# A change to a kernel

A Trainium2 kernel in raw Bass. Each change is traced through the code before it is run; then its result is given, and at the end why.

## The inputs

From the reference program:

~~~python
kernel_name = 'mk_vit_tower_d1_tok_img768_r4_4915f4'
~~~

The reference program's inputs, by name, type and shape:

~~~text
x: float32 [4, 3, 64, 64]
L0_tok_W0: float32 [64, 48]
L0_tok_b0: float32 [64]
L0_tok_W1: float32 [64, 192]
L0_tok_b1: float32 [64]
L0_tok_W2: float32 [64, 768]
L0_tok_b2: float32 [64]
L0_tok_Wf: float32 [192, 192]
L0_tok_bf: float32 [192]
L0_tok_idx0: int32 [4096]
L0_tok_idx1: int32 [1024]
L0_tok_idx2: int32 [256]
L0_attn_W_qkv: float32 [2304, 192]
L0_attn_W_out: float32 [192, 768]
L0_ffn_Wr: float32 [192, 8]
L0_ffn_w1: float32 [8, 192, 768]
L0_ffn_w3: float32 [8, 192, 768]
L0_ffn_w2: float32 [8, 768, 192]
L0_ffn_s1: float32 [192, 768]
L0_ffn_s3: float32 [192, 768]
L0_ffn_s2: float32 [768, 192]
~~~

## The kernel

This version passes the check below. Parts that the changes do not touch are left out, as marked.

~~~python
from contextlib import ExitStack
import numpy as np
import concourse.bass as bass
from concourse import mybir
ALU = mybir.AluOpType
ACT = mybir.ActivationFunctionType
AX = mybir.AxisListType
F32 = mybir.dt.float32
F32R = mybir.dt.float32r
I32 = mybir.dt.int32
P = 128
B = 4
CH = 3
GP = 16
EMB = 64
N1, C1 = 1024, 12
N2, C2 = 256, 48
X12 = 8 * B * C1 + 2 * B * C2
TOK = 256
N = B * TOK
NT = N // P
D = 192
KC = 2
TAIL = D - P
DW = P + 2 * TAIL
PLANES = 3
HEADS = 12
DH = 64
INNER = HEADS * DH
PAIRS = HEADS // 2
LOGIT_GAIN = 8.0
EXPERTS = 8
FF = 768
FM = FF // P
CAP = 320
CT = (P, P, CAP - 2 * P)
SLOTS = EXPERTS * CAP
DROPPED = 8192.0
SHARED_CHUNK = 512
RSQRT_START = float(0x5F3759DF)
RW = DW + 2
INIT_ROWS = 5
TRASH = N
LN_EPS = 1e-5
W13 = 2 * FF
def vit_tower(nc, ins, out):
    with ExitStack() as ctx:
        def sem(name):
            return ctx.enter_context(nc.semaphore(name))
        def sb(name, shape, dt=F32, where=ctx):
            return where.enter_context(nc.sbuf_tensor(name, shape, dt))
        slots_in = nc.dram_tensor("slots_in", [SLOTS, RW], F32, kind="Internal").ap()
        bank = ctx.enter_context(nc.psum_tensor("bank", [P, 8, 512], F32))
# ... lines 54 to 83 left out
        tok = ExitStack()
        idx0 = sb("idx0_s", [P, 2 * GP], I32, tok)
        idx12 = sb("idx12_s", [P, N1 + N2], I32, tok)
        patch_no = sb("patch_no", [P, 8 + 2], F32, tok)
# ... lines 88 to 91 left out
        x1p = sb("x1p", [B * C1, N1], F32, tok)
        g0 = sb("g0", [P, 2, GP, B * CH], F32, tok)
        s0 = sb("s0", [P, 2, B, GP * CH], F32, tok)
        s1g = sb("s1g", [P, B, 96], F32, tok)
        s2g = sb("s2g", [P, B, 96], F32, tok)
        w0t = sb("w0t", [GP * CH, EMB], F32, tok)
        w1t = sb("w1t", [96, 2, EMB], F32, tok)
        w2t = sb("w2t", [96, 8, EMB], F32, tok)
# ... lines 100 to 102 left out
        wft = sb("wft", [P, 2, D], F32, tok)
        x0t = sb("x0t", [GP * CH, 2, B, P], F32, tok)
        x1t = sb("x1t", [96, 2, B, 64], F32, tok)
        x2t = sb("x2t", [96, 8, B, 16], F32, tok)
# ... lines 107 to 149 left out
        idx12_in, x12_in = sem("idx12_in"), sem("x12_in")
        g0_in = [sem("g0_in_half0"), sem("g0_in_half1")]
        raw_in = [sem("raw_in_0"), sem("raw_in_1")]
        w2e_in = [sem("w2e_in_0"), sem("w2e_in_1")]
# ... lines 154 to 168 left out
        tok_copied = sem("tok_copied")
        fused = sem("fused")
        h_in = sem("h_in")
        wq_split = sem("wq_split")
        early_zeroed = sem("early_zeroed")
        xn_ready = sem("xn_ready")
# ... lines 175 to 179 left out
        k_ready = sem("k_ready")
        vproj_done = sem("vproj_done")
        v_ready = sem("v_ready")
        scores_done = sem("scores_done")
        max_ready = sem("max_ready")
        exp_done = sem("exp_done")
        norm_done = sem("norm_done")
        pt_done = sem("pt_done")
        pt_ready = sem("pt_ready")
        pv_done = sem("pv_done")
        o_ready = sem("o_ready")
        oproj_done = sem("oproj_done")
        resid_done = sem("resid_done")
        pool_hi = sem("pool_hi")
        pool_lo = sem("pool_lo")
        reg_waited = sem("reg_waited")
        raw_split = sem("raw_split")
        xn2_ready = sem("xn2_ready")
        xs1_ready = sem("xs1_ready")
        x2t_done = sem("x2t_done")
        x2_hi_ready = sem("x2_hi_ready")
        x2_lo_ready = sem("x2_lo_ready")
        wr_split = sem("wr_split")
        logits_done = sem("logits_done")
        lsh_ready = sem("lsh_ready")
        ex_ready = sem("ex_ready")
        topk_ready = sem("topk_ready")
        late_zeroed = sem("late_zeroed")
        sct_done = sem("sct_done")
        sct_copied = sem("sct_copied")
        sc_lo_ready = sem("sc_lo_ready")
        rank_rows = sem("rank_rows")
        rank_read = sem("rank_read")
        slot_ready = sem("slot_ready")
        gu_done = sem("gu_done")
        gate_ready = sem("gate_ready")
        hid_ready = sem("hid_ready")
        xdt_done = sem("xdt_done")
        xd_hi_ready = sem("xd_hi_ready")
        xd_lo_ready = sem("xd_lo_ready")
        ye_done = sem("ye_done")
        ye_copied = sem("ye_copied")
        ys_done = sem("ys_done")
        ys_read = sem("ys_read")
        onehot = we[:].rearrange("p a c n -> p (a c n)")
        STEPS = ["t2", "o2", "i2_0", "i2_1", "t1", "o1", "t0_0", "a_0", "t0_1", "a_1"]
        STEP = {s: i + 1 for i, s in enumerate(STEPS)}
        NPRE = 6
        X2_BANK = (6, 7, 6, 1)
        MSTEPS = [(c, m) for c in range(N // SHARED_CHUNK) for m in range(FM)]
        GROUPS = [(k, g) for k in range(2) for g in range(NT // 4)]
        block = ctx.enter_context(nc.Block())
        @block.sync
        def _(sp):
            sp.dma_start(idx0[:], ins["idx0"]).then_inc(idx_in, 16)
            sp.dma_start(idx12[:], ins["idx12"].broadcast_to((P, N1 + N2))).then_inc(idx12_in, 16)
            sp.dma_start(patch_no[:], ins["patch_no"]).then_inc(idx12_in, 16)
            sp.dma_start(x12[:], ins["x12"]).then_inc(x12_in, 16)
            raw_qkv = raw[:].rearrange("p a c -> p (a c)")[:, 0:KC * 3 * INNER]
            for dst, src in ((ident, "ident"), (w2t, "w2t"), (w1t, "w1t"), (w0t, "w0t"), (i1m, "i1m"), (i2m, "i2m"),
                             (bcat, "bcat"), (wft, "wft"), (tri, "tri"), (iota8, "iota8"), (token_no, "token_no"),
                             (trash_no, "trash_no")):
                sp.dma_start(dst[:], ins[src]).then_inc(consts_in, 16)
            sp.dma_start(wr_raw[:], ins["wr"]).then_inc(wr_in, 16)
            sp.dma_start(raw_qkv, ins["wqkv"]).then_inc(wqkv_in, 16)
            sp.dma_start(wo[:], ins["wo"]).then_inc(wo_in, 16)
            sp.dma_start(w2s[:], ins["w2"][EXPERTS]).then_inc(w2s_in, 16)
            for e in range(2):
                sp.dma_start(w2e[:, e], ins["w2"][e]).then_inc(w2e_in[e], 16)
            sp.wait_ge(empty_ready, 2)
            rows = slots_in.rearrange("(q p r) d -> q p (r d)", p=P, r=INIT_ROWS)
            for q in range(SLOTS // (P * INIT_ROWS)):
                sp.dma_start(rows[q], empty[:].rearrange("p r d -> p (r d)")).then_inc(slots_empty, 16)
            sp.dma_start(out[TRASH:TRASH + CAP].rearrange("(p r) d -> p r d", r=INIT_ROWS),
                         empty[0:CAP // INIT_ROWS, :, 0:D]).then_inc(out_base, 16)
            sp.wait_ge(wq_split, 2)
            sp.dma_start(raw[:, 0], ins["w13"][EXPERTS]).then_inc(raw_in[0], 16)
            sp.dma_start(raw[:, 1], ins["w13"][0]).then_inc(raw_in[1], 16)
            sp.wait_ge(raw_split, 1)
            sp.dma_start(raw[:, 0], ins["w13"][1]).then_inc(raw_in[0], 16)
            sp.wait_ge(scattered, 16 * 2 * NT)
            def load_slots(e, par):
                full = slots_in[bass.ds(e * CAP, 2 * P), :].rearrange("(t p) d -> p t d", p=P)
                sp.dma_start(xd[:, par, 0:2, :], full).then_inc(xd_in[par], 16)
                sp.dma_start(xd[0:CT[2], par, 2, :], slots_in[bass.ds(e * CAP + 2 * P, CT[2]), :]).then_inc(xd_in[par], 16)
            def load_up(e, par):
                sp.wait_ge(raw_split, e + 2)
                sp.dma_start(raw[:, 1 - par], ins["w13"][bass.ds(e + 2, 1)].rearrange("o p c -> (o p) c")).then_inc(raw_in[1 - par], 16)
            def load_down(e, par):
                sp.wait_ge(ye_done, 3 * e + 3)
                sp.dma_start(w2e[:, par], ins["w2"][bass.ds(e + 2, 1)].rearrange("o p m d -> (o p) m d")).then_inc(w2e_in[par], 16)
            load_slots(0, 0)
            load_slots(1, 1)
            for t in range(NT):
                sp.wait_ge(ys_read, t + 1)
                sp.dma_start(out[t * P:(t + 1) * P], h[:, t]).then_inc(out_base, 16)
            load_up(0, 0)
            sp.wait_ge(xd_lo_ready, 1)
            load_slots(2, 0)
            load_up(1, 1)
            load_down(0, 0)
            sp.wait_ge(xd_lo_ready, 2)
            load_slots(3, 1)
            with sp.Fori(1, EXPERTS // 2 - 1) as ee:
                for par in range(2):
                    e = 2 * ee + par
                    load_up(e, par)
                    load_down(e - 1, 1 - par)
                    sp.wait_ge(xd_lo_ready, e + 1)
                    load_slots(e + 2, par)
            load_down(EXPERTS - 3, 1)
        @block.gpsimd
        def _(pool):
            nc.gpsimd.memset(empty[:], 0.0).then_inc(empty_ready, 1)
            pool.wait_ge(idx_in, 16)
            for half in range(2):
                for g in range(GP):
                    c = half * GP + g
                    nc.gpsimd.indirect_dma_start(out=g0[:, half, g, :], out_offset=None, in_=ins["x0"],
                                                 in_offset=bass.IndirectOffsetOnAxis(ap=idx0[:, c:c + 1], axis=0)).then_inc(g0_in[half], 16)
            def split(n, dst):
                src = raw[:, n % 2]
                pool.wait_ge(raw_in[n % 2], 16 * (n // 2 + 1))
                nc.gpsimd.tensor_scalar(dst[:, 0:2].rearrange("p c n -> p (c n)"), src, 1.0, 0.0, ALU.mult, ALU.add).then_inc(pool_hi, 1)
                pool.wait_ge(pool_hi, n + 1)
                nc.gpsimd.tensor_tensor(dst[:, 2], src[:, 0:W13], dst[:, 0].bitcast(F32), ALU.subtract).then_inc(pool_lo, 1)
                pool.wait_ge(pool_lo, n + 1)
                nc.gpsimd.tensor_tensor(dst[TAIL:P, 1], src[TAIL:P, W13:2 * W13], dst[TAIL:P, 1].bitcast(F32), ALU.subtract).then_inc(raw_split, 1)
                pool.wait_ge(raw_split, n + 1)
            pool.wait_ge(g0_in[0], 16 * GP)
            pool.wait_ge(g0_in[1], 16 * GP)
            split(0, ws[:])
            pool.wait_ge(picked, 3)
# ... lines 313 to 327 left out
            def add_rows(e, par, before=None):
                if before is not None:
                    pool.wait_ge(added[1 - par], before)
                for s, rows in enumerate(CT):
                    pool.wait_ge(ye_copied, 3 * e + s + 1)
                    pool.sem_inc(reg_waited, 1)
                    nc.gpsimd.indirect_dma_start(out=out, out_offset=bass.IndirectOffsetOnAxis(ap=wn[0:rows, par, s, 1:2].bitcast(I32), axis=0),
                                                 in_=ye[0:rows, par, s, :], in_offset=None,
                                                 compute_op=ALU.add).then_inc(added[par], 16)
            def next_hi(e, par, landed):
                pool.wait_ge(raw_in[1 - par], 16 * landed)
                pool.wait_ge(gu_done, len(MSTEPS) + FM * e + FM)
                pool.sem_inc(reg_waited, 1)
                nc.gpsimd.tensor_scalar(we[:, par, 0:2].rearrange("p c n -> p (c n)"), raw[:, 1 - par], 1.0, 0.0, ALU.mult, ALU.add).then_inc(pool_hi, 1)
# ... lines 342 to 355 left out
        def _(pe):
            mm = nc.tensor.matmul
            def product(dst, w, x_hi, x_lo):
                mm(dst, w[:, 2], x_hi[:, 0], start=True, stop=False)
                mm(dst, w[:, 0], x_lo[:, 0], start=False, stop=False)
                mm(dst, w[:, 1], x_lo[:, 1], start=False, stop=False)
                mm(dst, w[:, 1], x_hi[:, 1], start=False, stop=False)
                return mm(dst, w[:, 0], x_hi[:, 0], start=False, stop=True)
            def product_by_token(dst, x_hi, x_lo, w):
                mm(dst, x_hi[:, 0], w[:, 2], start=True, stop=False)
                mm(dst, x_lo[:, 0], w[:, 0], start=False, stop=False)
                mm(dst, x_lo[:, 1], w[:, 1], start=False, stop=False)
                mm(dst, x_hi[:, 1], w[:, 1], start=False, stop=False)
                return mm(dst, x_hi[:, 0], w[:, 0], start=False, stop=True)
            pe.wait_ge(x12_split, 2)
            pe.wait_ge(picks, 1)
            for q in range(2):
                for i, part in enumerate((x12_lo, x12_hi)):
                    for k in range(2):
                        at = 8 * B * C1 + (k * B + 2 * q) * C2
                        t = mm(bank[0:2 * C2, 6, q * N2:(q + 1) * N2], part[:, at:at + 2 * C2], onehot[:, 8 * N1 + k * N2:8 * N1 + (k + 1) * N2],
                               start=(i == 0 and k == 0), stop=(i == 1 and k == 1))
            t.then_inc(picked, 1)
# ... lines 379 to 385 left out
            pe.wait_ge(grouped, 1)
            for b in range(B):
                t = nc.tensor.transpose(bank[0:96, 0, b * P:(b + 1) * P], s2g[:, b], ident[:])
            t.then_inc(pe_tok, 1)
            pe.wait_ge(tok_copied, STEP["t2"])
            for g in range(8):
                t = mm(bank[0:EMB, 2, 0:EMB], x2t[:, g].rearrange("p b t -> p (b t)"), w2t[:, g], start=(g == 0), stop=(g == 7))
            t.then_inc(pe_tok, 1)
            pe.wait_ge(tok_copied, STEP["o2"])
            for half in range(2):
                mm(bank[0:EMB, 6 + half, :], o2s[:], i2m[:, half], start=True, stop=True).then_inc(pe_tok, 1)
            pe.wait_ge(picks, 2)
            for half in range(2):
                for i, part in enumerate((x12_lo, x12_hi)):
                    for k in range(8):
                        t = mm(bank[0:B * C1, 4 + half, :], part[:, k * B * C1:(k + 1) * B * C1],
                               onehot[:, k * N1 + half * 512:k * N1 + (half + 1) * 512], start=(i == 0 and k == 0), stop=(i == 1 and k == 7))
                t.then_inc(picked, 1)
            for half in range(2):
                pe.wait_ge(picked_copied, 2 + half)
                for j in range(4 * half, 4 * half + 4):
                    t = nc.tensor.transpose(bank[:, 0, j * B * C1:(j + 1) * B * C1], x1p[:, j * P:(j + 1) * P], ident[0:B * C1, 0:B * C1])
            t.then_inc(turned, 1)
            pe.wait_ge(grouped, 2)
            for b in range(B):
                t = nc.tensor.transpose(bank[0:96, 1, b * P:(b + 1) * P], s1g[:, b], ident[:])
            t.then_inc(pe_tok, 1)
            pe.wait_ge(tok_copied, STEP["t1"])
            for q in range(2):
                for c in range(2):
                    t = mm(bank[:, 3, q * EMB:(q + 1) * EMB], x1t[:, c, 2 * q:2 * q + 2].rearrange("p b t -> p (b t)"), w1t[:, c],
                           start=(c == 0), stop=(c == 1))
            t.then_inc(pe_tok, 1)
            pe.wait_ge(tok_copied, STEP["o1"])
            for half in range(2):
                for q in range(2):
                    mm(bank[EMB:P, 4 + half, q * TOK:(q + 1) * TOK], o1s[:, q], i1m[:, half], start=True, stop=True)
            def turn_half(half):
                pe.wait_ge(grouped_0, half + 1)
                for b in range(B):
                    t = nc.tensor.transpose(bank[0:GP * CH, half, b * P:(b + 1) * P], s0[:, half, b], ident[:])
                t.then_inc(pe_tok, 1)
            def level_0(half):
                pe.wait_ge(tok_copied, STEP[f"t0_{half}"])
                mm(bank[0:EMB, 4 + half, :], w0t[:], x0t[:, half].rearrange("p b t -> p (b t)"),
                   start=True, stop=True).then_inc(pe_tok, 1)
            def fuse(half, b, done):
                dst = bank[:, (2, 6)[half] + b // 2, b % 2 * D:(b % 2 + 1) * D]
                mm(dst, cat_a[:, half, b], wft[:, 0], start=True, stop=False)
                t = mm(dst, cat_b[:, half, b], wft[0:EMB + 1, 1], start=False, stop=True)
                if done:
                    t.then_inc(fused, 1)
            turn_half(0)
            level_0(0)
            pe.wait_ge(tok_copied, STEP["a_0"])
            fuse(0, 0, False)
            fuse(0, 1, True)
            turn_half(1)
            fuse(0, 2, False)
            fuse(0, 3, True)
            level_0(1)
            pe.wait_ge(tok_copied, STEP["a_1"])
            fuse(1, 0, False)
            fuse(1, 1, True)
            fuse(1, 2, False)
            fuse(1, 3, True)
            def turn_x(b):
                pe.wait_ge(xn_ready, b + 1)
                for c in range(KC):
                    for half in range(2):
                        t = nc.tensor.transpose(bank[:, 6, c * TOK + half * P:c * TOK + (half + 1) * P],
                                                xn[:, half, c * P:(c + 1) * P], ident[:])
                t.then_inc(xt_done, 1)
            def project(col):
                product(bank[:, 4, 0:TOK], wq[:, :, col:col + P], xt_hi, xt_lo).then_inc(proj_done, 1)
            def project_q(b, p, first=False):
                if not first:
                    pe.wait_ge(k_ready, PAIRS * b + p)
                if p == 0:
                    pe.wait_ge(xt_lo_ready, b + 1)
                project(p * P)
            def project_k(b, p):
                pe.wait_ge(q_ready, PAIRS * b + p + 1)
                project(INNER + p * P)
            def project_v(side, sh, bk):
                cols = slice(2 * INNER + side * (INNER // 2), 2 * INNER + (side + 1) * (INNER // 2))
                rows = slice(sh * P, (sh + 1) * P)
                product_by_token(bank[:, bk, 0:INNER // 2], xt_hi[:, :, rows], xt_lo[:, :, rows], wq[:, :, cols]).then_inc(vproj_done, 1)
            def scores(b, hd):
                u = HEADS * b + hd
                if hd % 2 == 0:
                    pe.wait_ge(q_ready, PAIRS * b + hd // 2 + 1)
                    pe.wait_ge(k_ready, PAIRS * b + hd // 2 + 1)
                if hd >= 2:
                    pe.wait_ge(exp_done, u - 1)
                for half in range(2):
                    t = mm(bank[:, hd % 2, half * TOK:(half + 1) * TOK], qt[:, hd // 2 % 2, half * P:(half + 1) * P],
                           kz[:, hd // 2 % 2, hd % 2], start=True, stop=True)
                t.then_inc(scores_done, 1)
            def turn_probs(b, hd):
                u = HEADS * b + hd
                pe.wait_ge(norm_done, u + 1)
                if hd >= 2:
                    pe.wait_ge(pt_ready, u - 1)
                for sh in range(2):
                    for half in range(2):
                        t = nc.tensor.transpose(bank[:, 2 + hd % 2, sh * TOK + half * P:sh * TOK + (half + 1) * P],
                                                prob[:, hd % 2, half, sh * P:(sh + 1) * P], ident[:])
                t.then_inc(pt_done, 1)
            def values(b, hd):
                u = HEADS * b + hd
                pe.wait_ge(pt_ready, u + 1)
                if hd == 0:
                    pe.wait_ge(v_ready, 4 * b + 2)
                if hd == HEADS // 2:
                    pe.wait_ge(v_ready, 4 * b + 4)
                if hd % 2 == 0 and hd:
                    pe.wait_ge(o_ready, PAIRS * b + hd // 2)
                rows = slice(hd % 2 * DH, (hd % 2 + 1) * DH)
                for sh in range(2):
                    t = mm(bank[rows, 5, 0:TOK], v[:, sh, hd * DH:(hd + 1) * DH], prob_t[:, hd % 2, sh],
                           start=(sh == 0), stop=(sh == 1))
                t.then_inc(pv_done, 1)
            def project_out(b, half, bk):
                pe.wait_ge(o_ready, PAIRS * b + PAIRS)
                for p in range(PAIRS):
                    t = mm(bank[:, bk, 0:D], ot[:, p, half * P:(half + 1) * P], wo[:, p], start=(p == 0), stop=(p == PAIRS - 1))
                t.then_inc(oproj_done, 1)
            turn_x(0)
            pe.wait_ge(wq_split, 2)
            pe.wait_ge(early_zeroed, 1)
            project_q(0, 0, first=True)
            project_v(0, 0, 7)
            project_k(0, 0)
            pe.wait_ge(xt_lo_ready, 1)
            project_v(0, 1, 6)
            project_q(0, 1)
            pe.wait_ge(wo_in, 16)
            project_k(0, 1)
            scores(0, 0)
            def image(b, last):
                for hd in range(HEADS):
                    if hd < HEADS - 1:
                        scores(b, hd + 1)
                    elif not last:
                        scores(b + 1, 0)
                    if hd < HEADS - 4:
                        (project_k if hd % 2 else project_q)(b, hd // 2 + 2)
                    elif not last:
                        (project_k if hd % 2 else project_q)(b + 1, hd // 2 - 4)
                    elif hd > HEADS - 4:
                        turn_x2(hd - (HEADS - 3))
                    if hd == 3:
                        project_v(1, 1, 7)
                    if hd == 7 and not last:
                        pe.wait_ge(v_ready, 4 * b + 4)
                        turn_x(b + 1)
                    turn_probs(b, hd)
                    if hd == 1:
                        pe.wait_ge(v_ready, 4 * b + 2)
                        project_v(1, 0, 6)
                    if hd > 0:
                        values(b, hd - 1)
                    if hd == 9 and not last:
                        project_v(0, 0, 7)
                    if hd == 10 and not last:
                        project_v(0, 1, 6)
                values(b, HEADS - 1)
                if not last:
                    pe.wait_ge(v_ready, 4 * b + 6)
                else:
                    pe.wait_ge(x2_lo_ready, 3)
                project_out(b, 0, 7)
                project_out(b, 1, 6)
            def turn_x2(q):
                pe.wait_ge(xn2_ready, 2 * q + 2)
                if q == 0:
                    pe.wait_ge(v_ready, 4 * B)
                if q == 2:
                    pe.wait_ge(x2_lo_ready, 1)
                for c in range(KC):
                    for i in range(2):
                        t = nc.tensor.transpose(bank[:, X2_BANK[q], c * TOK + i * P:c * TOK + (i + 1) * P],
                                                xs[:, 0, 2 * q + i, c * P:(c + 1) * P], ident[:])
                t.then_inc(x2t_done, 1)
            with pe.Fori(0, B - 1) as b:
                image(b, False)
            image(B - 1, True)
            def logits(tiles):
                for t in tiles:
                    rows = slice(t * P, (t + 1) * P)
                    x = product_by_token(bank[:, 0, t * EXPERTS:(t + 1) * EXPERTS], x2_hi[:, :, rows], x2_lo[:, :, rows], wr)
                return x
            def hidden(n, weights, m, x_hi, x_lo, cols, w):
                pair = 4 + 2 * (m % 2)
                if not (isinstance(n, int) and n < 2):
                    pe.wait_ge(hid_ready, n - 1)
                for half in range(2):
                    at = half * FF + m * P
                    t = product(bank[:, pair + half, 0:w], weights[:, :, at:at + P], x_hi[:, :, cols], x_lo[:, :, cols])
                t.then_inc(gu_done, 1)
            def shared_hidden(n):
                c, m = MSTEPS[n]
                hidden(n, ws, m, x2_hi, x2_lo, slice(c * SHARED_CHUNK, (c + 1) * SHARED_CHUNK), SHARED_CHUNK)
# ... lines 590 to 613 left out
            for i in range(2 * NT):
# ... lines 615 to 620 left out
                for half in range(2):
                    dst = bank[:, b0 + half, :]
                    cols = slice(half * 512, (half + 1) * 512)
                    mm(dst, oh_t[:, k, t * P:(t + 1) * P], sc_lo[:, cols], start=True, stop=False)
                    x = mm(dst, oh_t[:, k, t * P:(t + 1) * P], sc_hi[:, cols], start=False, stop=True)
                x.then_inc(rank_rows, 1)
                if i % 2 == 1 and n < len(MSTEPS):
# ... lines 628 to 641 left out
            def turn_slots(e, par, first=False):
                if first:
                    pe.wait_ge(ys_read, NT)
                else:
                    pe.wait_ge(xd_lo_ready, e)
                pe.wait_ge(xd_in[par], 32 * (e // 2 + 1) if isinstance(e, int) else 32 * (e_pair[0] + 1))
                for c in range(KC):
                    for s, rows in enumerate(CT):
                        t = nc.tensor.transpose(bank[:, c, s * P:s * P + rows], xd[0:rows, par, s, c * P:(c + 1) * P],
                                                ident[0:rows, 0:rows])
                t.then_inc(xdt_done, 1)
            e_pair = [0]
            def expert(e, par, last):
# ... lines 655 to 664 left out
                for s, rows in enumerate(CT):
# ... lines 666 to 670 left out
                    t.then_inc(ye_done, 1)
            turn_slots(0, 0, first=True)
            e_pair_now = [0]
            expert(0, 0, False)
            expert(1, 1, False)
            with pe.Fori(1, EXPERTS // 2 - 1) as ee:
                e_pair[0] = ee
                e_pair_now[0] = ee
                expert(2 * ee, 0, False)
                expert(2 * ee + 1, 1, False)
            e_pair[0] = e_pair_now[0] = EXPERTS // 2 - 1
            expert(EXPERTS - 2, 0, False)
            expert(EXPERTS - 1, 1, True)
        @block.scalar
        def _(sc):
            fn = nc.scalar.activation
            def copied(step, *ops):
                sc.wait_ge(pe_tok, STEP[step])
                for x in ops:
                    last = x()
                last.then_inc(tok_copied, 1)
            def grouped_rows(dst, src, g):
                return fn(dst.rearrange("p b (g c) -> p g b c", g=g), src.rearrange("p (g b c) -> p g b c", g=g, b=dst.shape[1]), ACT.Copy)
            sc.wait_ge(picked, 1)
            fn(x2p[:].rearrange("p q n -> p (q n)"), bank[0:2 * C2, 6, :], ACT.Copy).then_inc(picked_copied, 1)
            sc.wait_ge(turned, 1)
            for q in range(2):
                x = grouped_rows(s2g[:, 2 * q:2 * q + 2], bank[:, 7, q * 4 * C2:(q + 1) * 4 * C2], 2)
            x.then_inc(grouped, 1)
            copied("t2", lambda: fn(x2t[:].rearrange("p g b t -> p b g t"), bank[0:96, 0, :].rearrange("p (b g t) -> p b g t", b=B, g=8), ACT.Copy))
            copied("o2", lambda: fn(o2s[:], bank[0:EMB, 2, 0:EMB], ACT.Copy))
            sc.wait_ge(consts_in, 16 * 12)
            for half in range(2):
                copied(f"i2_{half}", lambda: fn(cat_b[0:EMB, half].rearrange("p b t -> p (b t)"), bank[0:EMB, 6 + half, :],
                                                ACT.Identity, bias=bcat[0:EMB, 1:2]))
            for half in range(2):
                sc.wait_ge(picked, 2 + half)
                fn(x1p[:, half * 512:(half + 1) * 512], bank[0:B * C1, 4 + half, :], ACT.Copy).then_inc(picked_copied, 1)
            sc.wait_ge(turned, 2)
            grouped_rows(s1g[:], bank[:, 0, 0:8 * B * C1], 8).then_inc(grouped, 1)
            copied("t1", lambda: fn(x1t[:].rearrange("p c b t -> p b c t"), bank[0:96, 1, :].rearrange("p (b c t) -> p b c t", b=B, c=2), ACT.Copy))
            copied("o1", lambda: fn(o1s[:].rearrange("p q e -> p (q e)"), bank[:, 3, 0:2 * EMB], ACT.Copy))
            def copy_half(half):
                copied(f"t0_{half}", lambda: fn(x0t[:, half].rearrange("p b t -> p (b t)"), bank[0:GP * CH, half, :], ACT.Copy))
            def copy_level_0(half):
                copied(f"a_{half}", lambda: fn(cat_a[:, half].rearrange("p b t -> p (b t)"), bank[:, 4 + half, :],
                                               ACT.Identity, bias=bcat[:, 0:1]))
            def copy_h(half, q):
                sc.wait_ge(fused, 2 * half + q + 1)
                fn(h[:].rearrange("p (b i) d -> p i b d", i=2)[:, half, 2 * q:2 * q + 2],
                   bank[:, (2, 6)[half] + q, 0:2 * D].rearrange("p (b d) -> p b d", b=2), ACT.Copy).then_inc(h_in, 1)
            copy_half(0)
            copy_level_0(0)
            copy_h(0, 0)
            copy_half(1)
            copy_h(0, 1)
            copy_level_0(1)
            copy_h(1, 0)
            copy_h(1, 1)
            def copy_x(b):
                sc.wait_ge(xt_done, b + 1)
                fn(xt_hi[:].rearrange("p c t -> p (c t)"), bank[:, 6, :], ACT.Copy).then_inc(xt_hi_ready, 1)
            def copy_q(b, p):
                sc.wait_ge(proj_done, HEADS * b + 2 * p + 1)
                fn(qt[:, p % 2], bank[:, 4, 0:TOK], ACT.Copy, scale=LOGIT_GAIN).then_inc(q_ready, 1)
            def copy_v(n, side, sh, bk):
                sc.wait_ge(vproj_done, n)
                fn(v[:, sh, side * (INNER // 2):(side + 1) * (INNER // 2)], bank[:, bk, 0:INNER // 2], ACT.Copy).then_inc(v_ready, 1)
            def exps(b, hd):
                sc.wait_ge(max_ready, HEADS * b + hd + 1)
                for half in range(2):
                    last = fn(prob[:, hd % 2, half], bank[:, hd % 2, half * TOK:(half + 1) * TOK], ACT.Exp,
                              bias=negmax[:, hd % 2, half:half + 1], accum_out=rowsum[:, hd % 2, half:half + 1])
                last.then_inc(exp_done, 1)
            def copy_probs(b, hd):
                u = HEADS * b + hd
                sc.wait_ge(pt_done, u + 1)
                if hd >= 2:
                    sc.wait_ge(pv_done, u - 1)
                fn(prob_t[:, hd % 2].rearrange("p s t -> p (s t)"), bank[:, 2 + hd % 2, :], ACT.Copy).then_inc(pt_ready, 1)
            def copy_o(b, p):
                sc.wait_ge(pv_done, HEADS * b + 2 * p + 2)
                fn(ot[:, p], bank[:, 5, 0:TOK], ACT.Copy).then_inc(o_ready, 1)
            copy_x(0)
            copy_q(0, 0)
            copy_v(1, 0, 0, 7)
            copy_v(2, 0, 1, 6)
            copy_q(0, 1)
            exps(0, 0)
            def image(b, last):
                for hd in range(HEADS):
                    if hd < HEADS - 1:
                        exps(b, hd + 1)
                    elif not last:
                        exps(b + 1, 0)
                    if hd in (0, 2, 4, 6):
                        copy_q(b, hd // 2 + 2)
                    if hd in (8, 10) and not last:
                        copy_q(b + 1, hd // 2 - 4)
                    if hd > HEADS - 4 and last:
                        copy_x2(hd - (HEADS - 3))
                    if hd == 3:
                        copy_v(4 * b + 4, 1, 1, 7)
                    if hd == 7 and not last:
                        sc.wait_ge(proj_done, HEADS * (b + 1))
                        copy_x(b + 1)
# ... lines 777 to 787 left out
            def copy_x2(q):
                sc.wait_ge(x2t_done, q + 1)
                fn(x2_hi[:, :, q * TOK:(q + 1) * TOK], bank[:, X2_BANK[q], :].rearrange("p (c t) -> p c t", c=KC), ACT.Copy).then_inc(x2_hi_ready, 1)
            with sc.Fori(0, B - 1) as b:
                image(b, False)
            image(B - 1, True)
            def silu(n, m, w):
                sc.wait_ge(gu_done, n + 1)
                if not (isinstance(n, int) and n < 2):
                    sc.wait_ge(hid_ready, n - 1)
                fn(gate[:, m % 2, 0:w], bank[:, 4 + 2 * (m % 2), 0:w], ACT.Silu).then_inc(gate_ready, 1)
            for n in range(NPRE):
                silu(n, MSTEPS[n][1], SHARED_CHUNK)
                if n == 1:
                    copy_x2(3)
                    sc.wait_ge(xn2_ready, NT)
                    fn(xs[:, 1, :, 0:DW], xs[:, 0, :, 0:DW], ACT.Copy).then_inc(xs1_ready, 1)
                if n == 2:
                    sc.wait_ge(lsh_ready, 1)
                    fn(big[1][:], big[0][:], ACT.Exp).then_inc(ex_ready, 1)
            sc.wait_ge(late_zeroed, 3)
            sc.wait_ge(sct_done, 1)
            fn(sc_hi[0:EXPERTS], bank[0:EXPERTS, 0:2, :].rearrange("p a c -> p (a c)"), ACT.Copy).then_inc(sct_copied, 1)
            sc.wait_ge(sct_done, 2)
            fn(oh_t[0:EXPERTS, 0], bank[0:EXPERTS, 2:4, :].rearrange("p a c -> p (a c)"), ACT.Copy).then_inc(sct_copied, 1)
            sc.wait_ge(sct_done, 3)
            fn(oh_t[0:EXPERTS, 1], bank[0:EXPERTS, 0:2, :].rearrange("p a c -> p (a c)"), ACT.Copy).then_inc(sct_copied, 1)
            for n in range(NPRE, len(MSTEPS)):
                silu(n, MSTEPS[n][1], SHARED_CHUNK)
            def split_slots(e):
                sc.wait_ge(xdt_done, e + 1)
                fn(xd_hi[:], bank[:, 0:KC, 0:CAP], ACT.Copy).then_inc(xd_hi_ready, 1)
            def copy_out(e, par, stored=None):
                if stored is not None:
                    sc.wait_ge(added[par], stored)
                for s, rows in enumerate(CT):
                    sc.wait_ge(ye_done, 3 * e + s + 1)
                    fn(ye[0:rows, par, s], bank[0:rows, 2 + (3 * par + s) % 2, 0:D], ACT.Copy,
                       scale=wn[0:rows, par, s, 0:1]).then_inc(ye_copied, 1)
            def expert(e, par, last, stored=None):
                for m in range(FM):
                    silu(len(MSTEPS) + FM * e + m, m, CAP)
                if not last:
                    split_slots(e + 1)
                copy_out(e, par, stored)
# ... lines 833 to 838 left out
            expert(EXPERTS - 2, 0, False, 48 * (EXPERTS // 2 - 1))
            expert(EXPERTS - 1, 1, True, 48 * (EXPERTS // 2 - 1))
        @block.vector
        def _(vec):
# ... lines 843 to 845 left out
            def step(x):
                x.then_inc(dve, 1)
                steps[0] += 1
                vec.wait_ge(dve, offset[0] + steps[0])
# ... lines 850 to 862 left out
            def split_lo(src, dst, cols, signal):
                tt(dst[:, 2, cols], src[:, 0, cols], dst[:, 0, cols].bitcast(F32), ALU.subtract)
                tt(dst[TAIL:P, 1, cols], src[TAIL:P, 1, cols], dst[TAIL:P, 1, cols].bitcast(F32), ALU.subtract).then_inc(signal, 1)
# ... lines 866 to 877 left out
            def regroup(half):
                vec.wait_ge(g0_in[half], 16 * GP)
                nc.vector.tensor_copy(s0[:, half].rearrange("p b (g c) -> p b g c", g=GP),
                                      g0[:, half].rearrange("p g (b c) -> p b g c", b=B)).then_inc(grouped_0, 1)
            def inv_std_steps(m, a, n):
                cols = slice(a, a + n)
                var, y, t, half_v = ve[:, cols], rstd[:, cols], nt1[:, cols], hv[:, cols]
                yield ts(var, m[:, cols, 1], LN_EPS, None, ALU.add)
                yield ts(y.bitcast(I32), var.bitcast(I32), 1, None, ALU.arith_shift_right)
                yield ts(y.bitcast(I32), y.bitcast(I32), -1.0, RSQRT_START, ALU.mult, ALU.add)
                yield ts(half_v, var, -0.5, None, ALU.mult)
                for _ in range(3):
                    yield tt(t, y, y, ALU.mult)
                    yield tt(t, t, half_v, ALU.mult)
                    yield stt(y, t, 1.5, y, ALU.add, ALU.mult)
            def inv_std(m, a, n):
                for x in inv_std_steps(m, a, n):
                    step(x)
            def half_moments(half, images):
                for b in images:
                    c = half * B + b
                    step(nc.vector.bn_stats(stats[:, c], h[:, 2 * b + half]))
                    step(nc.vector.bn_aggr(mv[:, c], stats[:, c]))
            regroup(0)
            regroup(1)
            for q in range(2):
                vec.wait_ge(h_in, q + 1)
                half_moments(0, (2 * q, 2 * q + 1))
            inv_std(mv, 0, B)
            vec.wait_ge(h_in, 3)
            half_moments(1, (0,))
            inv_std(mv, B, 1)
            def normalize(b):
                for half in range(2):
                    t = 2 * b + half
                    m = mv[:, bass.ds(half * B + b, 1), 0]
                    r = rstd[:, bass.ds(half * B + b, 1)]
                    for to, cols in ((slice(0, D), slice(0, D)), (slice(D, DW), slice(P, D))):
                        x = ts(xn[:, half, to], h[:, bass.ds(t, 1), cols].rearrange("p o d -> p (o d)"), m, r, ALU.subtract, ALU.mult)
                x.then_inc(xn_ready, 1)
            def rest_x(b):
                vec.wait_ge(xt_hi_ready, b + 1)
                tt(xt_lo[:].rearrange("p c t -> p (c t)"), bank[:, 6, :], xt_hi[:].rearrange("p c t -> p (c t)").bitcast(F32),
                   ALU.subtract).then_inc(xt_lo_ready, 1)
            def copy_k(b, p):
                vec.wait_ge(proj_done, HEADS * b + 2 * p + 2)
                nc.vector.tensor_copy(kz[0:DH, p % 2, 0], bank[0:DH, 4, 0:TOK])
                nc.vector.tensor_copy(kz[DH:P, p % 2, 1], bank[DH:P, 4, 0:TOK]).then_inc(k_ready, 1)
            def head_max(b, hd):
                vec.wait_ge(scores_done, HEADS * b + hd + 1)
                nc.vector.tensor_reduce(negmax[:, hd % 2], bank[:, hd % 2, :].rearrange("p (h s) -> p h s", h=2), AX.X, ALU.max,
                                        negate=True).then_inc(max_ready, 1)
            def head_norm(b, hd):
                vec.wait_ge(exp_done, HEADS * b + hd + 1)
                step(nc.vector.reciprocal(rinv[:, hd % 2], rowsum[:, hd % 2]))
                for half in range(2):
                    x = ts(prob[:, hd % 2, half], prob[:, hd % 2, half], rinv[:, hd % 2, half:half + 1], None, ALU.mult)
                x.then_inc(norm_done, 1)
            normalize(0)
            rest_x(0)
            half_moments(1, (1,))
            copy_k(0, 0)
            vec.wait_ge(h_in, 4)
            half_moments(1, (2, 3))
            inv_std(mv, B + 1, B - 1)
            copy_k(0, 1)
            head_max(0, 0)
            head_norm(0, 0)
            def earlier_moments():
                for t in range(NT - 2):
                    yield nc.vector.bn_aggr(mv2[:, t], stats2[:, t])
                yield from inv_std_steps(mv2, 0, NT - 2)
            def image(b, last):
                moments = earlier_moments()
                for hd in range(HEADS):
                    if hd < HEADS - 1:
                        head_max(b, hd + 1)
                    elif not last:
                        head_max(b + 1, 0)
                    if hd in (1, 3, 5, 7):
                        copy_k(b, hd // 2 + 2)
                    if hd == 9 and not last:
                        copy_k(b + 1, 0)
                    if hd < HEADS - 1:
                        head_norm(b, hd + 1)
                    elif not last:
                        head_norm(b + 1, 0)
                        copy_k(b + 1, 1)
                    if hd == 5 and not last:
                        vec.wait_ge(xt_done, b + 1)
                        normalize(b + 1)
                    if hd == 7 and not last:
                        rest_x(b + 1)
                    if last:
                        for _, x in zip(range(3), moments):
                            step(x)
                    if hd == 8 and last:
                        vec.wait_ge(proj_done, HEADS * B)
                    if HEADS - 4 <= hd < HEADS - 1 and last:
                        for t in range(2):
                            normalize_2(2 * (hd - (HEADS - 4)) + t)
                    if hd > HEADS - 4 and last:
                        rest_x2(hd - (HEADS - 3))
                for half in range(2):
                    vec.wait_ge(oproj_done, 2 * b + half + 1)
                    ht = h[:, bass.ds(2 * b + half, 1)].rearrange("p o d -> p (o d)")
                    st = stats2[:, bass.ds(2 * b + half, 1)].rearrange("p o d -> p (o d)")
                    tt(ht, bank[:, 7 - half, 0:D], ht, ALU.add).then_inc(resid_done, 1)
                    vec.wait_ge(resid_done, 2 * b + half + 1)
                    step(nc.vector.bn_stats(st, ht))
            def normalize_2(t):
                ts(xs[:, 0, t, 0:D], h[:, t], mv2[:, t, 0:1], rstd[:, t:t + 1], ALU.subtract, ALU.mult)
                ts(xs[:, 0, t, D:DW], h[:, t, P:D], mv2[:, t, 0:1], rstd[:, t:t + 1], ALU.subtract, ALU.mult).then_inc(xn2_ready, 1)
            def rest_x2(q):
                vec.wait_ge(x2_hi_ready, q + 1)
                cols = slice(q * TOK, (q + 1) * TOK)
                tt(x2_lo[:, :, cols], bank[:, X2_BANK[q], :].rearrange("p (c t) -> p c t", c=KC), x2_hi[:, :, cols].bitcast(F32),
                   ALU.subtract).then_inc(x2_lo_ready, 1)
# ... lines 996 to 1001 left out
            offset[0] = per_image * (B - 2)
            image(B - 1, True)
            for t in (NT - 2, NT - 1):
                step(nc.vector.bn_aggr(mv2[:, t], stats2[:, t]))
# ... lines 1006 to 1008 left out
            def wide(x):
                return x.unsqueeze(2).to_broadcast([P, NT, EXPERTS])
            def mul_hidden(n, m, dst, w):
                vec.wait_ge(gate_ready, n + 1)
                tt(dst, gate[:, m % 2, 0:w], bank[:, 5 + 2 * (m % 2), 0:w], ALU.mult).then_inc(hid_ready, 1)
            done = [0]
            def shared_mul():
                n = done[0]
                if n < len(MSTEPS):
                    c, m = MSTEPS[n]
                    mul_hidden(n, m, hs[:, m, c * SHARED_CHUNK:(c + 1) * SHARED_CHUNK], SHARED_CHUNK)
                    done[0] += 1
# ... lines 1021 to 1038 left out
            def choose(k, vals, top, idx):
                step(nc.vector.tensor_reduce(top, vals, AX.X, ALU.max))
                step(tt(key, vals, wide(top), ALU.is_lt))
                step(stt(key, key, float(EXPERTS), iota8[:], ALU.mult, ALU.add))
                step(nc.vector.tensor_reduce(idx, key, AX.X, ALU.min))
                step(tt(oh[:, k], iota8[:], wide(idx), ALU.is_equal))
# ... lines 1045 to 1099 left out
            def rest_slots(e, par, added_before=None):
                vec.wait_ge(xd_hi_ready, e + 1)
                if added_before is not None:
                    vec.wait_ge(added[par], added_before)
                nc.vector.tensor_copy(wn[:, par, 0:2], xd[:, par, 0:2, DW:RW])
                nc.vector.tensor_copy(wn[0:CT[2], par, 2], xd[0:CT[2], par, 2, DW:RW])
                tt(xd_lo[:], bank[:, 0:KC, 0:CAP], xd_hi[:].bitcast(F32), ALU.subtract).then_inc(xd_lo_ready, 1)
            def next_lo(e, par, m):
                w = W13 // (FM // 2)
                cols = slice(m // 2 * w, (m // 2 + 1) * w)
                src, dst = raw[:, par].rearrange("p (c n) -> p c n", c=KC), we[:, 1 - par]
                if m == 0:
                    vec.wait_ge(pool_hi, e + 3)
                if m % 2 == 0:
                    tt(dst[:, 2, cols], src[:, 0, cols], dst[:, 0, cols].bitcast(F32), ALU.subtract)
                else:
                    x = tt(dst[TAIL:P, 1, cols], src[TAIL:P, 1, cols], dst[TAIL:P, 1, cols].bitcast(F32), ALU.subtract)
                    if m == FM - 1:
                        x.then_inc(raw_split, 1)
            def expert(e, par, added_before=None, splits=True):
                if not (isinstance(e, int) and e == 0):
                    vec.wait_ge(ye_done, 3 * e)
                for m in range(FM):
                    mul_hidden(len(MSTEPS) + FM * e + m, m, he[:, m], CAP)
                    if splits:
                        next_lo(e, par, m)
                if not (isinstance(e, int) and e == EXPERTS - 1):
                    rest_slots(e + 1, 1 - par, added_before)
# ... lines 1128 to 1135 left out
def _interp(n_in, n_out):
    pos = (np.arange(n_out, dtype=np.float32) + np.float32(0.5)) * np.float32(n_in / n_out) - np.float32(0.5)
    pos = np.clip(pos, 0.0, n_in - 1).astype(np.float32)
    i0 = np.floor(pos).astype(np.int64)
    i1 = np.minimum(i0 + 1, n_in - 1)
    w = (pos - i0).astype(np.float32)
    m = np.zeros((n_in, n_out), np.float32)
    m[i0, np.arange(n_out)] += np.float32(1.0) - w
    m[i1, np.arange(n_out)] += w
    return m
def _layout(x, W0, b0, W1, b1, W2, b2, Wf, bf, idx0, idx1, idx2, Wqkv, Wout, Wr, w1, w3, w2, s1, s3, s2):
    def patches(p):
        n = 64 // p
        return x.reshape(B, CH, n, p, n, p).transpose(2, 4, 0, 3, 5, 1).reshape(n * n, B * p * p * CH)
    a = {"x0": patches(1)}
    a["x12"] = np.concatenate([patches(2).reshape(P, 8 * B * C1), patches(4).reshape(P, 2 * B * C2)], 1)
    a["idx0"] = idx0.reshape(2, P, GP).transpose(1, 0, 2).reshape(P, 2 * GP)
    a["idx12"] = np.concatenate([idx1.reshape(64, 2, 8).transpose(2, 1, 0).reshape(1, N1),
                                 idx2.reshape(16, 8, 2).transpose(2, 1, 0).reshape(1, N2)], 1)
    place = np.arange(P, dtype=np.float32)[:, None]
    a["patch_no"] = np.concatenate([place * 8 + np.arange(8, dtype=np.float32), place * 2 + np.arange(2, dtype=np.float32)], 1)
    a["w0t"] = W0.T
    a["w1t"] = W1.T.reshape(2, 96, EMB).transpose(1, 0, 2)
# ... lines 1159 to 1182 left out
    def chunks(w):
        tail = np.concatenate([w[..., P:, :], w[..., P:, :]], -2)
        return np.stack([w[..., 0:P, :], tail], -2)
# ... lines 1186 to 1193 left out
def kernel(x, L0_tok_W0, L0_tok_b0, L0_tok_W1, L0_tok_b1, L0_tok_W2, L0_tok_b2, L0_tok_Wf, L0_tok_bf,
# ... lines 1195 to 1203 left out
    ins = {k: nc.dram_tensor(f"in_{k}", a.shape, mybir.dt.from_np(a.dtype), kind="ExternalInput").ap() for k, a in arrays.items()}
    out = nc.dram_tensor("out_tokens", (N + CAP, D), F32, kind="ExternalOutput").ap()
# ... lines 1206 to 1209 left out
~~~

## The check

Each version is built for the chip and then run in the instruction-level simulator with its race detector on. The run must end, and the outputs must be finite and agree with the reference within bounds. A version can fail by a data race, a semaphore race, a deadlock, NaN or inf, wrong values, a read of memory that it has not written, or a refusal by the build. The simulator fills memory that was never written with NaN and refuses most reads of bytes that still belong to an earlier tile.

## Change 1, to the kernel above

~~~diff
--- before.py
+++ after.py
@@ -224,6 +224,7 @@
         onehot = we[:].rearrange("p a c n -> p (a c n)")
         STEPS = ["t2", "o2", "i2_0", "i2_1", "t1", "o1", "t0_0", "a_0", "t0_1", "a_1"]
         STEP = {s: i + 1 for i, s in enumerate(STEPS)}
+        FUSED_AT = (((2, 0), (2, 1), (3, 0), (3, 1)), ((0, 0), (6, 0), (7, 0), (7, 1)))
         NPRE = 6
         X2_BANK = (6, 7, 6, 1)
         MSTEPS = [(c, m) for c in range(N // SHARED_CHUNK) for m in range(FM)]
@@ -243,6 +244,7 @@
             sp.dma_start(wr_raw[:], ins["wr"]).then_inc(wr_in, 16)
             sp.dma_start(raw_qkv, ins["wqkv"]).then_inc(wqkv_in, 16)
             sp.dma_start(wo[:], ins["wo"]).then_inc(wo_in, 16)
+            sp.wait_ge(g0_in[1], 16 * GP)
             sp.dma_start(w2s[:], ins["w2"][EXPERTS]).then_inc(w2s_in, 16)
             for e in range(2):
                 sp.dma_start(w2e[:, e], ins["w2"][e]).then_inc(w2e_in[e], 16)
@@ -430,7 +432,8 @@
                 mm(bank[0:EMB, 4 + half, :], w0t[:], x0t[:, half].rearrange("p b t -> p (b t)"),
                    start=True, stop=True).then_inc(pe_tok, 1)
             def fuse(half, b, done):
-                dst = bank[:, (2, 6)[half] + b // 2, b % 2 * D:(b % 2 + 1) * D]
+                at = FUSED_AT[half][b]
+                dst = bank[:, at[0], at[1] * D:(at[1] + 1) * D]
                 mm(dst, cat_a[:, half, b], wft[:, 0], start=True, stop=False)
                 t = mm(dst, cat_b[:, half, b], wft[0:EMB + 1, 1], start=False, stop=True)
                 if done:
@@ -445,7 +448,7 @@
             fuse(0, 3, True)
             level_0(1)
             pe.wait_ge(tok_copied, STEP["a_1"])
-            fuse(1, 0, False)
+            fuse(1, 0, True)
             fuse(1, 1, True)
             fuse(1, 2, False)
             fuse(1, 3, True)
@@ -715,18 +718,20 @@
             def copy_level_0(half):
                 copied(f"a_{half}", lambda: fn(cat_a[:, half].rearrange("p b t -> p (b t)"), bank[:, 4 + half, :],
                                                ACT.Identity, bias=bcat[:, 0:1]))
-            def copy_h(half, q):
-                sc.wait_ge(fused, 2 * half + q + 1)
-                fn(h[:].rearrange("p (b i) d -> p i b d", i=2)[:, half, 2 * q:2 * q + 2],
-                   bank[:, (2, 6)[half] + q, 0:2 * D].rearrange("p (b d) -> p b d", b=2), ACT.Copy).then_inc(h_in, 1)
+            def copy_h(n, half, b, images):
+                bk, place = FUSED_AT[half][b]
+                sc.wait_ge(fused, n)
+                fn(h[:].rearrange("p (b i) d -> p i b d", i=2)[:, half, b:b + images],
+                   bank[:, bk, place * D:(place + images) * D].rearrange("p (b d) -> p b d", b=images), ACT.Copy).then_inc(h_in, 1)
             copy_half(0)
             copy_level_0(0)
-            copy_h(0, 0)
+            copy_h(1, 0, 0, 2)
             copy_half(1)
-            copy_h(0, 1)
+            copy_h(2, 0, 2, 2)
             copy_level_0(1)
-            copy_h(1, 0)
-            copy_h(1, 1)
+            copy_h(3, 1, 0, 1)
+            copy_h(4, 1, 1, 1)
+            copy_h(5, 1, 2, 2)
             def copy_x(b):
                 sc.wait_ge(xt_done, b + 1)
                 fn(xt_hi[:].rearrange("p c t -> p (c t)"), bank[:, 6, :], ACT.Copy).then_inc(xt_hi_ready, 1)
@@ -935,9 +940,10 @@
                 x.then_inc(norm_done, 1)
             normalize(0)
             rest_x(0)
+            vec.wait_ge(h_in, 4)
             half_moments(1, (1,))
             copy_k(0, 0)
-            vec.wait_ge(h_in, 4)
+            vec.wait_ge(h_in, 5)
             half_moments(1, (2, 3))
             inv_std(mv, B + 1, B - 1)
             copy_k(0, 1)
~~~

### Trace

1. The hunks in order.
 - `FUSED_AT` gives a bank and a D-wide place per half and image: half 0 gets (2,0), (2,1), (3,0), (3,1); half 1 gets (0,0), (6,0), (7,0), (7,1).
 - SP gains `sp.wait_ge(g0_in[1], 16 * GP)` before the loads of `w2s` and `w2e`.
 - `fuse` takes its PSUM destination from `FUSED_AT`.
 - `fuse(1, 0, ...)` now increments `fused`.
 - `copy_h` becomes five ACT copies on `fused` 1 to 5, each incrementing `h_in`.
 - The vector engine waits for `h_in` 4 before `half_moments(1, (1,))` and for 5 before images 2 and 3.

2. Table and shapes. D is 192, so place 0 is columns 0 to 191 and place 1 is columns 192 to 383, inside the 512 fp32 columns of a bank. Half 0 formerly used `2 + b // 2` with `b % 2`, giving (2,0), (2,1), (3,0), (3,1): unchanged. Half 1 formerly used (6,0), (6,1), (7,0), (7,1). Image 0 moves to bank 0, image 1 moves to place 0 of bank 6, and images 2 and 3 stay in bank 7. Each fuse is a two-matmul group with `start=True` first, closed before the next one opens, so no open group loses its bits.

3. The new SP wait. Could it block for ever? The gathers that increment `g0_in[1]` sit on the Pool queue behind only `pool.wait_ge(idx_in, 16)`, and `idx0` is SP's first DMA. Sixteen gathers at 16 each give 256, which is `16 * GP`. Pool's later waits come after those gathers. The wait is satisfied by work issued earlier, and the loads behind it merely start later. Closed for deadlock. A reader of `w2s` or `w2e` still has its own load semaphore to wait on.

4. Counts of `fused`. `fuse(0,1,True)` gives 1, `fuse(0,3,True)` 2, `fuse(1,0,True)` 3, `fuse(1,1,True)` 4, `fuse(1,3,True)` 5. The ACT calls are `copy_h(1,0,0,2)`, `copy_h(2,0,2,2)`, `copy_h(3,1,0,1)`, `copy_h(4,1,1,1)`, `copy_h(5,1,2,2)`. Each wait names the increment that ends its images. The third reads bank 0 columns 0:192 into half 1, image 0; the fourth reads bank 6 columns 0:192; the fifth reads bank 7 columns 0:384 for images 2 and 3. Source and destination have equal shapes, and a PSUM to SBUF `ACT.Copy` is legal for ScalarE.

5. Do the vector reads see finished rows? `half_moments(0, ...)` uses `h_in` 1 and 2, each a pair of half-0 images. `vec.wait_ge(h_in, 3)` precedes image 0 of half 1, which copy 3 writes. The new wait for 4 precedes image 1, and the wait for 5 precedes images 2 and 3. `normalize(0)` reads tiles 0 and 1 of `h`, written by copies 1 and 3. The SBUF side is ordered.

6. Bank 0 as a new destination. Is it still being read when `fuse(1, 0)` writes it? `turn_half(0)` wrote it, and ACT read it under `copied("t0_0", ...)`. PE passed `pe.wait_ge(tok_copied, STEP["t0_0"])` in `level_0(0)`, long before. `turn_half(1)` uses bank 1. The next printed writer of bank 0 is `scores(0, 0)`, behind `turn_x(0)`, whose `xn_ready` wait follows the vector wait for `h_in` 3. That value means copy 3 has read bank 0. This place closes.

7. Bank 6 before the write. Its earlier user is `i2_0`, read by ACT under `tok_copied` step 3, and PE waited for `a_1`, step 10, before `fuse(1, 1)`. Closed on that side.

8. Bank 6 after the write. What is the next PE write there? After the fuses, PE runs `turn_x(0)`. Its only wait is `pe.wait_ge(xn_ready, b + 1)`, that is 1, and then it transposes into `bank[:, 6, c * TOK + half * P:...]`, covering columns 0 to 511 on all partitions. The value 1 of `xn_ready` comes from `normalize(0)`. Ahead of that on the vector queue are `vec.wait_ge(h_in, 3)`, `half_moments(1, (0,))` and `inv_std(mv, B, 1)`.

9. Formerly `h_in` 3 meant the copy of bank 6, images 0 and 1 together, had finished, so this chain released bank 6 to `turn_x(0)`. Now `h_in` 3 means only that bank 0 has been read. The read of bank 6 is copy 4, which raises `h_in` to 4. The vector engine first waits for 4 after `normalize(0)` and after `rest_x(0)`, too late to guard the `xn_ready` increment that PE uses.

10. Does another chain order copy 4 before `turn_x(0)`? PE's waits for `wq_split` and `early_zeroed` stand after `turn_x(0)`. ACT order puts copies 4 and 5 before `copy_x(0)`, but `copy_x(0)` itself waits for `xt_done`, which `turn_x(0)` raises; that orders later accesses only. The `fused` increment orders the matmul before the read, not the read before the next PE write. No printed line closes it. The Trainium skill's "PSUM — Partial Sum Buffer" says that a TensorE write and a ScalarE read on one bank and quadrant must be kept apart by a semaphore, since the chip does not arbitrate. Here the columns overlap as well.

11. Could timing hide it? The vector chain after `h_in` 3 holds two moment steps and thirteen `inv_std` steps (four plus three times three), then four normalising operations. Copy 4 probably ends during that time, so values may come out right. That is duration, not a dependency, and a late ACT copy would read transposed `xn` in place of the fused rows.

12. Bank 7. Copy 5 reads it, and `project_v(0, 0, 7)` writes it next. That follows `project_q(0, 0, first=True)`, which waits for `xt_lo_ready` 1; `rest_x(0)` waits for `xt_hi_ready`, raised by `copy_x(0)` behind copy 5 on ACT. ScalarE's queue is strict FIFO by the Trainium skill's PSUM page, and the completion of `copy_x(0)` carries the order. This closes, and it is the chain that bank 6's first overwrite lacks.

13. Other users. `_layout` and `kernel` are partly left out and have no printed link to these banks. No wait on `h_in` is met by a wrong increment, since all increments come from ACT in order. The forecast is a data race on PSUM bank 6, between ACT's `copy_h(4, 1, 1, 1)` read and PE's `turn_x(0)` transposes. It exists on every schedule as a missing order. Wrong values or a deadlock rank well below it.

Verdict before the run: it fails with a data race (chance of passing: 8 in 100).

### Result

The version failed with a data race.

~~~text
PsumBankConflict: PSUM bank conflict (core 0): PE WRITE(bank) and the earlier Activation READ(bank) both use PSUM bank 6, partitions 0-31, and nothing orders them: the earlier instruction is Activation instruction #20 and engine PE is only synchronized with Activation instructions through #19.
Prior Instruction I-2345 : ACT Activation wait:S[fused]>=4 out=[dt.float32@h_set+576:[[1536, 128], [1, 192]]] in=[dt.float32@bank_set+3072:[[4096, 128], [1, 192]], 0, 1, 0] func=ActivationFunctionType.Copy  update:S[h_in]++1
Current Instruction I-670 :  PE Matmult wait:S[xn_ready]>=1 out=[dt.float32@bank_set+3072:[[4096, 128], [1, 128]]] in=[dt.float32@ident_set:[[128, 128], [1, 128]], dt.float32@xn_set:[[512, 128], [1, 128]]] start_tensor_calc=True stop_tensor_calc=True is_transpose=True tile_size=(128, 128) tile_position=(0, 0) 
~~~

## Trying a fix

Steps 8 to 10 found it: I-2345, `copy_h(4, 1, 1, 1)`, reads bank 6 and raises `h_in` to 4, while I-670 in `turn_x(0)` waits only for `xn_ready` 1. Moving image 1 to bank 1 removes the overlap without delaying `turn_x(0)` for that copy.

~~~diff
--- before.py
+++ after.py
@@ -225,5 +225,5 @@
         STEPS = ["t2", "o2", "i2_0", "i2_1", "t1", "o1", "t0_0", "a_0", "t0_1", "a_1"]
         STEP = {s: i + 1 for i, s in enumerate(STEPS)}
-        FUSED_AT = (((2, 0), (2, 1), (3, 0), (3, 1)), ((0, 0), (6, 0), (7, 0), (7, 1)))
+        FUSED_AT = (((2, 0), (2, 1), (3, 0), (3, 1)), ((0, 0), (1, 0), (7, 0), (7, 1)))
         NPRE = 6
         X2_BANK = (6, 7, 6, 1)
~~~

Bank 1's previous ACT read is `t0_1`, covered by PE's wait for `a_1`. Its next printed writer, `scores(0, 1)`, follows a wait on `q_ready`, raised by `copy_q(0, 0)` behind copy 4 on ACT. Bank 6 has no fused rows left. Counts stay as they were. The remaining risk is a left-out user of bank 1, or a left-out wait that still takes `h_in` 4 for the last copy; both seem unlikely. Chance of passing: 86 in 100.

The patched version passed the check.

The pass confirms that with image 1 in bank 1 the missing order is gone and no other fault shows in the check; the patched version was not run on a chip. The patch cures the fault: no fused rows are left in bank 6, and `turn_x(0)` gains no wait. It gives up no part of the change. The try guessed that no left-out line uses bank 1 or still takes `h_in` 4 for the last copy.

## Why change 1 failed

The rule is that of the Trainium skill's PSUM page: a TensorE write and a ScalarE read of one bank and quadrant need a semaphore between them. Before change 1, `h_in` 3 came from `copy_h(1, 0)`, which read images 0 and 1 out of bank 6, so the chain through `normalize(0)` and `xn_ready` put `turn_x(0)` after that read.

The missing order is real on a chip (not run). By the same page the hardware does not arbitrate, and an overlap in time raises an error and mostly gives wrong reads; whether the two overlap depends on when copy 4 runs against the end of the vector chain.

The trace in hindsight. The forecast was right. Steps 8 and 9 decided it, and the message confirms both instructions.

Step 3 is loose: "behind only `pool.wait_ge(idx_in, 16)`" leaves out the memset and the 16 half-0 gathers also ahead; its no-deadlock conclusion stands. Step 9 says `h_in` 3 "means only that bank 0 has been read"; copies 1 and 2 have by then read banks 2 and 3 too. Step 11's count, 4 + 9 = 13, holds, and step 11 rightly refused duration as an order. Step 12's closing of bank 7 was not tested by the failing run, which stopped earlier; the patched version leaves that chain as it was and passed.

To carry over. When a PSUM copy is split into several with new semaphore values, follow each bank to its next writer and check that some chain of waits, by the new values or by another semaphore, still puts that writer after the copy that now reads that bank.
